# A change to a kernel

A Trainium2 kernel in raw Bass. Each change is traced through the code before it is run; then its result is given, and at the end why.

## The inputs

From the reference program:

~~~python
kernel_name = 'mk_recurrent_d4_jaxref_r8_d4bd1c'
~~~

The reference program's inputs, by name, type and shape:

~~~text
L0_attn_x: float32 [8, 512, 128]
L0_attn_w_attn: float32 [384, 128]
L0_attn_w_proj: float32 [128, 128]
L0_ffn_gate_w: float32 [16, 128]
L0_ffn_expert_bias: float32 [16]
L0_ffn_w_gate: float32 [16, 128, 128]
L0_ffn_w_up: float32 [16, 128, 128]
L0_ffn_w_down: float32 [16, 128, 128]
L0_ffn_shared_gate_w: float32 [128, 128]
L0_ffn_shared_up_w: float32 [128, 128]
L0_ffn_shared_down_w: float32 [128, 128]
L1_attn_qkv_w: float32 [128, 384]
L1_attn_qkv_b: float32 [384]
L1_attn_out_w: float32 [128, 128]
L1_attn_out_b: float32 [128]
L1_ffn_Wg: float32 [8, 128]
L1_ffn_W1: float32 [8, 128, 512]
L1_ffn_W2: float32 [8, 512, 128]
L2_attn_Wq: float32 [128, 128]
L2_attn_Wk: float32 [128, 128]
L2_attn_Wv: float32 [128, 128]
L2_attn_Wo: float32 [128, 128]
L2_attn_bo: float32 [128]
L2_ffn_W_fc: float32 [512, 128]
L2_ffn_ln_w: float32 [512]
L2_ffn_ln_b: float32 [512]
L2_ffn_W_proj: float32 [128, 512]
L3_attn_Wq: float32 [128, 128]
L3_attn_bq: float32 [128]
L3_attn_Wk: float32 [128, 128]
L3_attn_bk: float32 [128]
L3_attn_Wv: float32 [128, 128]
L3_attn_bv: float32 [128]
L3_attn_Wo: float32 [128, 128]
L3_attn_bo: float32 [128]
L3_ffn_router_w: float32 [8, 128]
L3_ffn_w1: float32 [8, 512, 128]
L3_ffn_b1: float32 [8, 512]
L3_ffn_w2: float32 [8, 128, 512]
L3_ffn_b2: float32 [8, 128]
~~~

## The kernel

This version passes the check below. Parts that the changes do not touch are left out, as marked.

~~~python
from contextlib import ExitStack
import numpy as np
import concourse.bass as bass
from concourse import mybir
F32 = mybir.dt.float32
F32R = mybir.dt.float32r
BF16 = mybir.dt.bfloat16
ALU = mybir.AluOpType
ACT = mybir.ActivationFunctionType
AX = mybir.AxisListType
P = 128
D = 128
B, T = 8, 512
NB = T // P
H, HD = 16, 8
# ... lines 16 to 30 left out
        self.sem, self.per = sems.new(name), per
    def now(self, b, n):
        return (b + 1) * self.per + n
# ... lines 34 to 49 left out
        dve.tensor_scalar(m["xn"][:, i, :], block_of(m["x"], k, i), m["mean_var"][:, i, 0:1],
                          m["rstd"][:, i:i + 1], ALU.subtract, ALU.mult).then_inc(s["xn"].sem, 1)
def prep_gpsimd(pool, s, m, k):
    pool.wait_ge(s["mean_var"].sem, s["mean_var"].now(k, NB))
    pool.sem_inc(m["passed"], 1)
    pool.tensor_scalar(m["var_eps"][:, :], m["mean_var"][:, :, 1], LN_EPS, 1.0, ALU.add,
                       ALU.mult).then_inc(s["var_eps"].sem, 1)
    pool.wait_ge(s["var_eps"].sem, s["var_eps"].now(k, 1))
    pool.tensor_tensor(m["rstd"][:, :], m["var_eps"][:, :], m["minus_half"][:, :],
                       ALU.pow).then_inc(s["rstd"].sem, 1)
def prep_tensor(pe, s, m, k, bank):
    pe.wait_ge(s["xn"].sem, s["xn"].now(k, NB))
# ... lines 62 to 74 stand in the diff
    m["stats"] = sb("stats", [P, NB, 6], F32)
    m["mean_var"] = sb("mean_var", [P, NB, 2], F32)
    m["var_eps"] = sb("var_eps", [P, NB], F32)
    m["rstd"] = sb("rstd", [P, NB], F32)
    m["xn"] = sb("xn", [P, NB, D], F32)
    m["xnT"] = sb("xnT", [P, T], F32)
    m["xnT_hi"] = sb("xnT_hi", [P, T], F32R)
    m["xnT_lo"] = sb("xnT_lo", [P, T], F32R)
def product3(pe, out, w_hi, w_lo, m):
    pe.matmul(out, w_hi, m["xnT_hi"][:, :], start=True, stop=False)
    pe.matmul(out, w_lo, m["xnT_hi"][:, :], start=False, stop=False)
    return pe.matmul(out, w_hi, m["xnT_lo"][:, :], start=False, stop=True)
# ... lines 87 to 90 left out
E8, FC = 8, 4
# ... lines 92 to 97 left out
def softmax_layer(nc, layer, g, d):
    power_law = layer == 3
    with ExitStack() as ctx:
# ... lines 101 to 105 left out
        NPIECE = E8 * FC * P // 512
        wup_hi = sb("wup_hi", [P, E8 * FC * P], F32R)
        wup_lo = sb("wup_lo", [P, E8 * FC * P], F32R)
        wdn = sb("wdn", [P, E8, FC, D], F32)
        wqk_hi = sb("wqk_hi", [P, 2, 4, P], F32R)
        wqk_lo = sb("wqk_lo", [P, 2, 4, P], F32R)
        wv = sb("wv", [P, D], F32)
# ... lines 113 to 117 left out
        b1 = sb("b1", [P, E8, FC], F32)
# ... lines 119 to 150 left out
        NH = len(range(E8 * FC))
        s = signals(sems, layer, **PREP, qk_ps=8, qk_hi=8, qk_lo=8, qm=16, v_ps=1,
# ... lines 153 to 156 left out
                    up=NH, hid=NH, dn=NH, y_mul=E8, y=E8 - 1, gate=1, upd=1, updT=1, x_new=1)
# ... lines 158 to 164 left out
        w_down = sems.new(f"w_down_{layer}")
        block = ctx.enter_context(nc.Block())
        bank = g["bank"]
        QK_SPLITS = 4
        small = [(wv, d["wv"]), (wo, d["wo"]), (wr, d["wr"]), (bqk, d["bqk"]), (bv, d["bv"]),
# ... lines 170 to 173 left out
        N_SPLIT = QK_SPLITS + NPIECE
        N_PIECES = N_SPLIT + E8 * P // 512
        def piece(n):
            if n < QK_SPLITS:
# ... lines 178 to 180 left out
            if n < N_SPLIT:
                c = slice((n - QK_SPLITS) * 512, (n - QK_SPLITS + 1) * 512)
                return wup_hi[:, c], wup_lo[:, c], d["wup"][:, c]
            c = slice((n - N_SPLIT) * 512, (n - N_SPLIT + 1) * 512)
            return select[:, :, :].rearrange("k e p -> k (e p)")[:, c], None, d["select"][:, c]
        def staged(n):
            src = piece(n)[2]
            return stage[n % len(stage)][0:src.shape[0], 0:src.shape[1]]
        @block.sync
        def _(sync):
            for x in s.values():
                sync.sem_inc(x.sem, x.per)
            for tile, src in small:
                sync.dma_start(tile[:], src).then_inc(w_small, 16)
            for n in range(N_PIECES):
# ... lines 196 to 203 stand in the diff
            prep_gpsimd(pool, s, m, 0)
            fills = [(k4[96:P, :, :].bitcast(F32), 1.0), (qm[96:P, :, :].bitcast(F32), 0.0),
                     (neg_max[:, :, :], 0.0), (c_t[:, :].bitcast(F32), 0.0), (lg[:, :, :], -3e38),
                     (two[:, :, :], -3e38), (probs[:, :, 896:1024], 0.0),
                     (vs[:, :, :, :, :].bitcast(F32), 0.0)]
            for par in range(2):
                for j in range(4):
                    c = 64 * (1 - par) + 16 * j
                    fills.append((vs[:, par, :, j, c:c + 16].bitcast(F32), 1.0))
            pool.wait_ge(s["rstd"].sem, s["rstd"].now(0, 1))
            for n, (tile, value) in enumerate(fills):
                if n:
                    pool.wait_ge(setup, n)
                pool.memset(tile, value).then_inc(setup, 1)
            with pool.Fori(0, B) as b:
                def masked(h):
                    gr = h // 4
                    pool.wait_ge(s["qk_lo"].sem, s["qk_lo"].now(b, 2 * gr + 1))
# ... lines 222 to 241 left out
                for gr in range(4):
                    for h in range(4 * gr, 4 * gr + 4):
                        masked_max(h)
                    for h in range(4 * gr + 7, 4 * gr + 11):
                        if 8 <= h < H:
                            pool.wait_ge(s["qm_max"].sem, s["qm_max"].now(b, 4 * gr + 4))
                            masked(h)
                pool.wait_ge(s["qm_max"].sem, s["qm_max"].now(b, 16))
                prep_gpsimd(pool, s, m, b + 1)
                pool.wait_ge(s["gate"].sem, s["gate"].now(b, 1))
                pool.wait_ge(s["updT"].sem, s["updT"].before(b, 1))
                pool.tensor_tensor(upd[:, :], gate[:, :], s_t[:, :], ALU.mult)\
                    .then_inc(s["upd"].sem, 1)
# ... lines 255 to 261 stand in the diff
            act.wait_ge(w_small, N_SMALL)
            act.wait_ge(w_lo, N_SPLIT)
            act.wait_ge(setup, SETUP)
            with act.Fori(0, B) as b:
                act.preload_act_table_set(EXP_LN)
                for n in range(8):
                    a, gr = n % 2, n // 2
                    act.wait_ge(s["qk_ps"].sem, s["qk_ps"].now(b, n + 1))
                    if n == 0:
                        act.wait_ge(s["qm"].sem, s["qm"].before(b, 16))
                        act.wait_ge(s["s_ps"].sem, s["s_ps"].before(b, 48))
                    out = (k4 if a else q4)[0:96, gr, :]
                    act.activation(out, bank[3 + n % 4][0:96, :], ACT.Identity,
                                   bias=bqk[0:96, a, gr:gr + 1]).then_inc(s["qk_hi"].sem, 1)
                def router_exp():
                    act.wait_ge(s["route"].sem, s["route"].now(b, 12))
                    act.activation(lg_exp[:, :, :], lg_rel[:, :, :], ACT.Exp)\
                        .then_inc(s["lg_exp"].sem, 1)
                def max_to_sbuf(gr):
                    act.wait_ge(s["maxT"].sem, s["maxT"].now(b, gr + 1))
                    act.activation(q4[96:112, gr, :], bank[5][96:112, :], ACT.Copy)\
                        .then_inc(s["max_t"].sem, 1)
                def exps(h):
# ... lines 285 to 293 left out
                    for k, (lo, end) in enumerate(HALVES):
# ... lines 295 to 300 left out
                        act.activation(p_hi[:, h % 2, lo:end], probs[:, h % 2, lo:end], ACT.Copy)\
                            .then_inc(s["p_hi"].sem, 1)
                def denominator(gr):
                    rows = slice(64, 128) if gr % 2 == 0 else slice(0, 64)
                    act.wait_ge(s["pv"].sem, s["pv"].now(b, 4 * gr + 4))
                    if gr >= 2:
                        act.wait_ge(s["o_t"].sem, s["o_t"].now(b, gr - 1))
                    else:
                        act.wait_ge(s["o_t"].sem, s["o_t"].before(b, gr + 3))
                    act.activation(den_inv[rows, :], bank[6 + gr % 2][rows, :], ACT.Ln)\
                        .then_inc(s["den_ln"].sem, 1)
                    act.wait_ge(s["den_ln"].sem, s["den_ln"].now(b, gr + 1))
# ... lines 313 to 321 stand in the diff
                        denominator(h // 4 - 1)
                denominator(3)
                def hidden(n):
                    e, f = n // FC, n % FC
                    act.wait_ge(s["up"].sem, s["up"].now(b, n + 1))
                    if n >= 3:
                        act.wait_ge(s["dn"].sem, s["dn"].now(b, n - 2))
                    else:
                        act.wait_ge(s["dn"].sem, s["dn"].before(b, NH - 2 + n))
                    act.activation(hid[:, n % 3, :], bank[n % 3][:, :],
                                   ACT.Gelu if power_law else ACT.Silu,
                                   bias=b1[:, e, f:f + 1] if power_law else 0.0)\
                        .then_inc(s["hid"].sem, 1)
                hidden(0)
                hidden(1)
                act.wait_ge(s["s_ps_out"].sem, s["s_ps_out"].now(b, 1))
                act.wait_ge(s["upd"].sem, s["upd"].before(b, 1))
                act.activation(s_t[:, :], bank[6][:, :], ACT.Identity, bias=bo[:, 0:1])\
                    .then_inc(s["s_t"].sem, 1)
                act.wait_ge(s["cT_ps"].sem, s["cT_ps"].now(b, 1))
                act.wait_ge(s["c_ps"].sem, s["c_ps"].before(b, E8))
# ... lines 343 to 348 stand in the diff
                    if e:
                        act.wait_ge(s["y_mul"].sem, s["y_mul"].now(b, e))
# ... lines 351 to 363 stand in the diff
                dve.wait_ge(w_hi, n + 1)
                hi, lo, _ = piece(n)
                dve.tensor_tensor(lo, staged(n), hi.bitcast(F32), ALU.subtract).then_inc(w_lo, 1)
            dve.wait_ge(w_hi, N_PIECES)
            with dve.Fori(0, B) as b:
                def values():
                    dve.wait_ge(s["v_ps"].sem, s["v_ps"].now(b, 1))
                    dve.wait_ge(s["vs"].sem, s["vs"].before(b, 8))
                    dve.tensor_tensor(v_f[:, :, :],
                                      bank[7][:, :].rearrange("p (i e) -> p i e", i=NB),
                                      bv[:, :].unsqueeze(1).to_broadcast([P, NB, D]), ALU.add)\
                        .then_inc(s["v_f"].sem, 1)
                def group_values(gr):
                    dve.wait_ge(s["v_f"].sem, s["v_f"].now(b, 1))
                    if gr >= 2:
                        dve.wait_ge(s["pv"].sem, s["pv"].now(b, 4 * (gr - 1)))
                    else:
                        dve.wait_ge(s["pv"].sem, s["pv"].before(b, 4 * (gr + 3)))
                    par = gr % 2
                    v = v_f[:, :, 32 * gr:32 * gr + 32].rearrange("p i (j e) -> p i j e", j=4)
                    def part(at):
                        t0 = vs[:, par, 0, 0, 64 * par + at:64 * par + at + HD]
                        return bass.AP(tensor=t0.tensor, offset=t0.offset,
                                       ap=[t0.ap[0], [4 * P, NB], [P + 16, 4], [1, HD]])
                    dve.tensor_copy(part(0), v).then_inc(s["vs"].sem, 1)
                    dve.wait_ge(s["vs"].sem, s["vs"].now(b, 2 * gr + 1))
                    dve.tensor_tensor(part(HD), v, part(0).bitcast(F32), ALU.subtract)\
                        .then_inc(s["vs"].sem, 1)
                def route(n):
                    dve.wait_ge(s["route"].sem, s["route"].now(b, n))
                def route_top():
                    dve.wait_ge(s["lg_ps"].sem, s["lg_ps"].now(b, 1))
                    dve.tensor_copy(lg[:, :, 0:E8],
                                    bank[7][:, 0:NB * E8].rearrange("p (i e) -> p i e", i=NB))\
                        .then_inc(s["route"].sem, 1)
                    route(1)
                    dve.sem_inc(m["passed"], 1)
                    for i in range(NB):
                        dve.max(top[:, i, :], lg[:, i, :]).then_inc(s["route"].sem, 1)
                    route(5)
                    dve.tensor_copy(two[:, :, 0:2], top[:, :, 0:2]).then_inc(s["route"].sem, 1)
                    route(6)
                    dve.sem_inc(m["passed"], 1)
                    for i in range(NB):
                        dve.match_replace(rest[:, i, :], two[:, i, :], lg[:, i, :], 3e38)\
                            .then_inc(s["route"].sem, 1)
                    route(10)
                    dve.tensor_tensor(chosen[:, :, :], rest[:, :, 0:E8], lg[:, :, 0:E8],
                                      ALU.not_equal).then_inc(s["route"].sem, 1)
                    dve.tensor_tensor(lg_rel[:, :, :], lg[:, :, 0:E8],
                                      top[:, :, 0:1].to_broadcast([P, NB, E8]), ALU.subtract)\
                        .then_inc(s["route"].sem, 1)
                def route_rest():
                    dve.wait_ge(s["lg_exp"].sem, s["lg_exp"].now(b, 1))
                    dve.tensor_tensor(c_raw[:, :, :], lg_exp[:, :, :], chosen[:, :, :], ALU.mult)\
                        .then_inc(s["route"].sem, 1)
                    route(13)
                    dve.tensor_reduce(c_sum[:, :], c_raw[:, :, :], AX.X, ALU.add)\
                        .then_inc(s["route"].sem, 1)
                    route(14)
                    dve.reciprocal(c_inv[:, :], c_sum[:, :]).then_inc(s["route"].sem, 1)
                    route(15)
                    dve.wait_ge(s["cT_ps"].sem, s["cT_ps"].before(b, 1))
                    dve.tensor_tensor(c_tok[:, :, :], c_raw[:, :, :],
                                      c_inv[:, :].unsqueeze(2).to_broadcast([P, NB, E8]),
                                      ALU.mult).then_inc(s["route"].sem, 1)
                for n in range(8):
                    a, gr = n % 2, n // 2
                    rows = slice(64, 96) if a == 0 else slice(32, 64)
                    tile = (k4 if a else q4)[:, gr, :]
                    dve.wait_ge(s["qk_hi"].sem, s["qk_hi"].now(b, n + 1))
                    dve.scalar_tensor_tensor(out=tile[rows, :], in0=bank[3 + n % 4][rows, :],
                                             scalar=bqk[rows, a, gr:gr + 1],
                                             in1=tile[rows, :].bitcast(F32), op0=ALU.add,
# ... lines 438 to 446 stand in the diff
                            dve.wait_ge(s["maxT"].sem, s["maxT"].now(b, h // 4))
                        else:
                            dve.wait_ge(s["maxT"].sem, s["maxT"].before(b, 4))
                    for k, i in enumerate(reversed(range(NB))):
                        bk, lo, n = MAX_AT[i]
                        ready = 4 * h + (k + 1 if k < 2 else 4)
                        dve.wait_ge(s["max_ps"].sem, s["max_ps"].now(b, ready))
                        dve.tensor_reduce(neg_max[:, i, 96 + h:97 + h], bank[bk][:, lo:lo + n],
                                          AX.X, ALU.max, negate=True)\
                            .then_inc(s["neg_max"].sem, 1)
                def normalise(gr):
                    num = slice(64, 128) if gr % 2 else slice(0, 64)
                    den = slice(0, 64) if gr % 2 else slice(64, 128)
                    dve.wait_ge(s["den_inv"].sem, s["den_inv"].now(b, gr + 1))
                    if gr == 0:
                        dve.wait_ge(s["s_ps_out"].sem, s["s_ps_out"].before(b, 1))
                    dve.tensor_tensor(o_t[num, gr // 2, :], bank[6 + gr % 2][num, :],
                                      den_inv[den, :], ALU.mult).then_inc(s["o_t"].sem, 1)
                def lower(h):
                    for k, (lo, end) in enumerate(HALVES):
                        dve.wait_ge(s["p_hi"].sem, s["p_hi"].now(b, 2 * h + k + 1))
                        dve.tensor_tensor(p_lo[:, h % 2, lo:end], probs[:, h % 2, lo:end],
                                          p_hi[:, h % 2, lo:end].bitcast(F32), ALU.subtract)\
# ... lines 470 to 477 stand in the diff
                    if h % 4 == 2 and h > 4:
                        normalise(h // 4 - 1)
                        if h // 4 < 3:
                            group_values(h // 4 + 1)
                normalise(3)
                dve.wait_ge(s["c_hi"].sem, s["c_hi"].now(b, 1))
                dve.tensor_tensor(c_t[32:32 + E8, :], bank[7][0:E8, :],
# ... lines 485 to 490 stand in the diff
                        dve.wait_ge(s["gate"].sem, s["gate"].before(b, 1))
                    elif e > 1:
                        dve.wait_ge(s["y"].sem, s["y"].now(b, e - 1))
                    out = y_one[:, :] if e else acc[:, :]
                    if power_law:
                        dve.scalar_tensor_tensor(out=out, in0=bank[3 + e % 2][:, :],
                                                 scalar=b2[:, e:e + 1], in1=c_all[:, :],
                                                 op0=ALU.add, op1=ALU.mult)\
                            .then_inc(s["y_mul"].sem, 1)
                    else:
                        dve.tensor_tensor(out, bank[3 + e % 2][:, :], c_all[:, :], ALU.mult)\
                            .then_inc(s["y_mul"].sem, 1)
                    if e:
                        dve.wait_ge(s["y_mul"].sem, s["y_mul"].now(b, e + 1))
                        dve.tensor_tensor(acc[:, :], acc[:, :], y_one[:, :], ALU.add)\
# ... lines 506 to 512 stand in the diff
                                  ALU.add).then_inc(s["x_new"].sem, 1)
        @block.tensor
        def _(pe):
            prep_tensor(pe, s, m, 0, bank[7])
            pe.wait_ge(w_small, N_SMALL)
            pe.wait_ge(setup, SETUP)
            pe.wait_ge(w_lo, N_SPLIT)
            pe.wait_ge(w_hi, N_PIECES)
            def queries_keys(k, n):
                a, gr = n % 2, n // 2
                if n >= 4:
                    pe.wait_ge(s["qk_lo"].sem, s["qk_lo"].now(k, n - 3))
                elif n < 2:
                    pe.wait_ge(s["y_mul"].sem, s["y_mul"].before(k, E8 - 1 + n))
                elif n == 2:
# ... lines 528 to 532 left out
            def first_queries_keys(k):
                pe.wait_ge(s["xnT_hi"].sem, s["xnT_hi"].now(k, 1))
                pe.wait_ge(s["xnT_lo"].sem, s["xnT_lo"].now(k, 1))
                for n in range(3):
                    queries_keys(k, n)
            first_queries_keys(0)
            with pe.Fori(0, B) as b:
                pe.wait_ge(s["xnT"].sem, s["xnT"].now(b, 1))
                def per_block(w, n, signal):
                    for i in range(NB):
                        last = pe.matmul(bank[7][:, i * n:(i + 1) * n],
                                         m["xnT"][:, i * P:(i + 1) * P], w, start=True, stop=True)
                    last.then_inc(s[signal].sem, 1)
# ... lines 546 to 557 stand in the diff
                            pe.wait_ge(s["max_t"].sem, s["max_t"].now(b, h // 4))
                        pe.matmul(bank[bk][:, lo:lo + n], qm[0:96, h % 8, i * P:(i + 1) * P],
                                  k4[0:96, gr, 0:n], start=True, stop=False)
                        last = pe.matmul(bank[bk][:, lo + i * P:lo + (i + 1) * P],
                                         g["ident_bf"][:, :], g["causal_q"][:, :],
                                         start=False, stop=True)
                        last.then_inc(s["max_ps"].sem, 1)
                def transpose_max(gr):
                    pe.wait_ge(s["neg_max"].sem, s["neg_max"].now(b, 16 * gr + 16))
                    for i in range(NB):
                        last = pe.transpose(bank[5][0:112, i * P:(i + 1) * P], neg_max[:, i, :],
                                            g["ident"][:, :])
                    last.then_inc(s["maxT"].sem, 1)
                def scores(h):
                    gr = h // 4
                    pe.wait_ge(s["qm_max"].sem, s["qm_max"].now(b, h + 1))
                    for c, blocks in enumerate([(0,), (1,), (3, 2)]):
                        if h:
                            pe.wait_ge(s["probs"].sem, s["probs"].now(b, 3 * (h - 1) + c + 1))
                        else:
                            pe.wait_ge(s["hid"].sem, s["hid"].before(b, NH))
# ... lines 579 to 597 left out
                def times_values(h):
                    gr, par = h // 4, h // 4 % 2
                    if h % 4 == 0:
                        pe.wait_ge(s["vs"].sem, s["vs"].now(b, 2 * gr + 2))
                        if gr == 0:
                            pe.wait_ge(s["qk_lo"].sem, s["qk_lo"].now(b, 8))
                        elif gr == 1:
                            pe.wait_ge(s["route"].sem, s["route"].now(b, 1))
                        else:
                            pe.wait_ge(s["o_t"].sem, s["o_t"].now(b, gr - 1))
                    for k, (kb, q0, at) in enumerate(PV_AT):
                        n = T - q0
                        pe.wait_ge(s["p_lo"].sem, s["p_lo"].now(b, 2 * h + 1 + k // 2))
                        pe.matmul(bank[6 + par][:, q0:T], vs[:, par, kb, h % 4, :],
                                  p_hi[:, h % 2, at:at + n], start=h % 4 == 0 and k == 0,
                                  stop=False)
                        last = pe.matmul(bank[6 + par][:, q0:T], vs[:, par, kb, h % 4, :],
# ... lines 615 to 624 stand in the diff
                    max_scores(h)
                transpose_max(0)
                max_scores(4)
                for h in range(H):
                    scores(h)
                    if h + AHEAD_MAX < H:
                        max_scores(h + AHEAD_MAX)
                    if h:
# ... lines 633 to 639 stand in the diff
                    else:
                        pe.wait_ge(s["probs"].sem, s["probs"].now(b, 48))
                    c = slice(n * P, (n + 1) * P)
# ... lines 643 to 649 stand in the diff
                pe.matmul(bank[6][:, :], wo[:, 1, :], o_t[:, 1, :], start=False, stop=True)\
                    .then_inc(s["s_ps_out"].sem, 1)
                pe.wait_ge(s["route"].sem, s["route"].now(b, 16))
                for i in range(NB):
                    last = pe.transpose(bank[7][0:E8, i * P:(i + 1) * P], c_tok[:, i, :],
                                        g["ident"][:, :])
                last.then_inc(s["cT_ps"].sem, 1)
                def down(n):
                    e, f = n // FC, n % FC
                    pe.wait_ge(s["hid"].sem, s["hid"].now(b, n + 1))
                    if n == 0:
                        pe.wait_ge(w_down, 16)
                    if f == 0 and e >= 2:
                        pe.wait_ge(s["y_mul"].sem, s["y_mul"].now(b, e - 1))
                    elif n == 0:
                        pe.wait_ge(s["neg_max"].sem, s["neg_max"].now(b, 64))
                    pe.matmul(bank[3 + e % 2][:, :], wdn[:, e, f, :], hid[:, n % 3, :],
                              start=(f == 0), stop=(f == FC - 1)).then_inc(s["dn"].sem, 1)
                def spread(e):
                    if e:
                        pe.wait_ge(s["c_all"].sem, s["c_all"].now(b, e))
                    else:
                        pe.wait_ge(s["c_lo"].sem, s["c_lo"].now(b, 1))
                        pe.wait_ge(s["max_t"].sem, s["max_t"].now(b, 4))
                    pe.matmul(bank[5][:, :], select[:, e, :], c_t[:, :], start=True, stop=True)\
                        .then_inc(s["c_ps"].sem, 1)
# ... lines 676 to 682 stand in the diff
                    if n == 20:
                        prep_tensor(pe, s, m, b + 1, bank[7])
                down(NH - 2)
                down(NH - 1)
                first_queries_keys(b + 1)
                pe.wait_ge(s["upd"].sem, s["upd"].now(b, 1))
                for i in range(NB):
                    last = pe.transpose(bank[6][:, i * P:(i + 1) * P], upd[:, i * P:(i + 1) * P],
                                        g["ident"][:, :])
                last.then_inc(s["updT"].sem, 1)
E16 = 16
ROUTE_SCALE = 2.826
# ... lines 695 to 699 left out
def linear_tiles(m, sb):
    m["e_qk"] = sb("e_qk", [P, 2, 2 * D], F32)
    m["phi"] = sb("phi", [P, 2, 2 * D], F32)
    m["v_one"] = sb("v_one", [P, 2, H, HW], F32)
    m["u"] = sb("u", [P, NB, H * UW], F32)
    m["u_sum"] = sb("u_sum", [P, 2, H * UW], F32)
    m["w"] = sb("w", [P, H * UW], F32)
    m["num"] = sb("num", [P, H, HW], F32)
    m["den"] = sb("den", [P, H], F32)
    m["den_inv"] = sb("den_inv", [P, H], F32)
# ... lines 710 to 716 left out
def linear_scalar(act, s, m, b, i, bank):
# ... lines 718 to 725 left out
    act.activation(m["v_one"][:, i % 2, :, 0:HD],
                   qkv[:, 2 * D:3 * D].rearrange("p (h e) -> p h e", h=H), ACT.Copy)\
# ... lines 728 to 742 left out
def linear_vector_phi(dve, s, m, b, i, bank):
# ... lines 744 to 756 left out
    phi_k = phi[:, D:2 * D].rearrange("p (h d) -> p h d", h=H)
    shape = [P, H, HD, HW]
    dve.tensor_tensor(m["u"][:, i, :].rearrange("p (h d e) -> p h d e", h=H, d=HD),
# ... lines 760 to 762 left out
def linear_vector_out(dve, s, m, b, i, psum, eps):
# ... lines 764 to 774 left out
    dve.tensor_reduce(m["num"][:, :, :],
                      m["w"][:, :].rearrange("p (h d e) -> p h e d", h=H, d=HD), AX.X, ALU.add)\
# ... lines 777 to 785 left out
    dve.tensor_tensor(m["o"][:, i, :].rearrange("p (h e) -> p h e", h=H), m["num"][:, :, 0:HD],
                      m["den_inv"][:, :].unsqueeze(2).to_broadcast([P, H, HD]), ALU.mult)\
        .then_inc(s["o"].sem, 1)
def linear_tensor_qkv(pe, s, m, b, i, bank):
    if i >= 2:
        pe.wait_ge(s["phi"].sem, s["phi"].now(b, i - 1))
    pe.matmul(bank[4 + i % 2][:, 0:3 * D], m["xnT"][:, i * P:(i + 1) * P], m["wqkv"][:, :],
# ... lines 793 to 807 left out
def linear_layer(nc, layer, g, d):
    moe = layer == 0
    with ExitStack() as ctx:
# ... lines 811 to 816 left out
        bank, psum = g["bank"], g["psum"]
        names = dict(PREP, **LIN)
        small = [(m["wqkv"], d["wqkv"]), (m["wo"], d["wo"])]
        if moe:
            NE = E16 + 1
            wup_hi = sb("wup_hi", [P, NE, 2, P], F32R)
            wup_lo = sb("wup_lo", [P, NE, 2, P], F32R)
            wdn = sb("wdn", [P, NE, D], F32)
# ... lines 825 to 847 left out
            names.update(lg_ps=1, lg_exp=1, route=16, cT_ps=1, c_hi=1, c_lo=1, up=NE, silu=NE,
# ... lines 849 to 853 left out
        else:
# ... lines 855 to 878 left out
            names.update(up=4, hid=4, mean_ps=1, cen=4, sq=4, var_ps=1, var_eps_t=1, rstd_t=1,
# ... lines 880 to 889 left out
        w_down = sems.new(f"w_down_{layer}")
# ... lines 891 to 893 left out
        def _(sync):
# ... lines 895 to 898 left out
            if moe:
                for n in range(N_PIECES):
# ... lines 901 to 904 left out
                    if n == 0:
                        sync.dma_start(wdn[:], d["wdn"]).then_inc(w_down, 16)
# ... lines 907 to 928 left out
                prep_gpsimd(pool, s, m, b + 1)
                if not moe:
                    pool.wait_ge(s["var_eps_t"].sem, s["var_eps_t"].now(b, 1))
                    pool.wait_ge(s["z"].sem, s["z"].before(b, 4))
                    pool.tensor_tensor(rstd_t[:, :], var_eps_t[:, :], m["minus_half"][:, :],
                                       ALU.pow).then_inc(s["rstd_t"].sem, 1)
                pool.wait_ge(s["gate"].sem, s["gate"].now(b, 1))
                pool.wait_ge(s["s_t"].sem, s["s_t"].now(b, 1))
                last_use = s["updT" if moe else "x_new"]
                pool.wait_ge(last_use.sem, last_use.before(b, 1))
                pool.tensor_tensor(m["upd"][:, :], m["gate"][:, :], m["s_t"][:, :], ALU.mult)\
                    .then_inc(s["upd"].sem, 1)
# ... lines 941 to 947 stand in the diff
                act.preload_act_table_set(EXP_LN)
                linear_scalar(act, s, m, b, 0, bank)
                linear_scalar(act, s, m, b, 1, bank)
                if moe:
                    act.wait_ge(s["lg_ps"].sem, s["lg_ps"].now(b, 1))
                    act.activation(lg_exp[:, :, :], bank[6][:, 0:NB * E16]
                                   .rearrange("p (i e) -> p i e", i=NB), ACT.Exp, scale=-1.0)\
                        .then_inc(s["lg_exp"].sem, 1)
                linear_scalar(act, s, m, b, 2, bank)
                linear_scalar(act, s, m, b, 3, bank)
                act.wait_ge(s["oT_ps"].sem, s["oT_ps"].now(b, 1))
                act.activation(m["oT"][:, :], bank[6][:, :], ACT.Copy).then_inc(s["oT"].sem, 1)
                if moe:
                    act.wait_ge(s["s_ps_out"].sem, s["s_ps_out"].now(b, 1))
                    act.wait_ge(s["upd"].sem, s["upd"].before(b, 1))
                    act.activation(m["s_t"][:, :], bank[5][:, :], ACT.Copy)\
# ... lines 964 to 966 left out
                    act.activation(c_t[0:E16, :], bank[7][0:E16, :], ACT.Copy)\
                        .then_inc(s["c_hi"].sem, 1)
                    for e in range(NE):
                        act.wait_ge(s["up"].sem, s["up"].now(b, e + 1))
# ... lines 971 to 976 left out
                        if e < E16:
# ... lines 978 to 982 left out
                            act.activation(c_all[:, e % 2, :], bank[5][:, :], ACT.Copy)\
                                .then_inc(s["c_all"].sem, 1)
                else:
                    for c in range(4):
                        act.wait_ge(s["up"].sem, s["up"].now(b, c + 1))
                        if c == 0:
                            act.wait_ge(s["cen"].sem, s["cen"].before(b, 4))
                        act.activation(hid[:, c, :], bank[c][:, :], ACT.Gelu)\
                            .then_inc(s["hid"].sem, 1)
                    for c in range(4):
                        act.wait_ge(s["cen"].sem, s["cen"].now(b, c + 1))
                        if c == 0:
# ... lines 995 to 1001 stand in the diff
                    act.activation(m["gate"][:, :], bank[4][:, :], ACT.Silu)\
                        .then_inc(s["gate"].sem, 1)
                else:
                    act.wait_ge(s["z"].sem, s["z"].now(b, 4))
                    act.activation(m["gate"][:, :], z[:, :, :].rearrange("p i d -> p (i d)"),
                                   ACT.Silu).then_inc(s["gate"].sem, 1)
        def router(dve, b):
            def route(n):
                dve.wait_ge(s["route"].sem, s["route"].now(b, n))
            def done(ins):
                ins.then_inc(s["route"].sem, 1)
# ... lines 1013 to 1043 left out
        def experts(dve, b):
# ... lines 1045 to 1047 left out
            for e in range(NE):
# ... lines 1049 to 1052 left out
                elif e == 0:
                    dve.wait_ge(s["hid"].sem, s["hid"].before(b, E16))
                elif e >= 2:
# ... lines 1056 to 1059 left out
                if not shared:
# ... lines 1061 to 1064 left out
                    elif e == 0:
# ... lines 1066 to 1112 left out
            prep_vector(dve, s, m, b + 1)
            dve.wait_ge(s["var_ps"].sem, s["var_ps"].now(b, 1))
            dve.wait_ge(s["rstd_t"].sem, s["rstd_t"].before(b, 1))
            dve.tensor_scalar(var_eps_t[:, :], bank[6][:, 0:NB], LN_EPS, None, ALU.add)\
                .then_inc(s["var_eps_t"].sem, 1)
            dve.wait_ge(s["dn"].sem, s["dn"].now(b, 1))
            dve.wait_ge(s["rstd_t"].sem, s["rstd_t"].now(b, 1))
            dve.wait_ge(s["gate"].sem, s["gate"].before(b, 1))
            for i in range(NB):
                dve.scalar_tensor_tensor(out=z[:, i, :], in0=bank[4][:, i * P:(i + 1) * P],
                                         scalar=rstd_t[:, i:i + 1], in1=ffn_bias[:, :],
                                         op0=ALU.mult, op1=ALU.add).then_inc(s["z"].sem, 1)
# ... lines 1125 to 1131 stand in the diff
                dve.tensor_copy(select[:, :, :].rearrange("k e p -> k (e p)"), select_raw[:, :])
            else:
                ternary_weights(dve)
            with dve.Fori(0, B) as b:
                linear_vector_phi(dve, s, m, b, 0, bank)
                linear_vector_phi(dve, s, m, b, 1, bank)
                if moe:
                    router(dve, b)
                for i in range(NB):
                    linear_vector_out(dve, s, m, b, i, psum, 1e-6 if moe else 1e-5)
                    if i + 2 < NB:
                        linear_vector_phi(dve, s, m, b, i + 2, bank)
                if moe:
# ... lines 1145 to 1151 stand in the diff
                dve.tensor_tensor(xb, xb, (bank[6] if moe else m["upd"])[:, :]
                                  .rearrange("p (i d) -> p i d", i=NB), ALU.add)\
                    .then_inc(s["x_new"].sem, 1)
        @block.tensor
        def _(pe):
            prep_tensor(pe, s, m, 0, bank[7])
            pe.wait_ge(w_small, N_SMALL)
            pe.wait_ge(setup, 2)
            if not moe:
                pe.wait_ge(ternary, 2)
                pe.matmul(bank[0][:, 0:2], g["ones"][:, :], abs_sum[:, :], start=True, stop=True)\
                    .then_inc(gamma_ps, 1)
# ... lines 1164 to 1169 left out
            with pe.Fori(0, B) as b:
                pe.wait_ge(s["xnT"].sem, s["xnT"].now(b, 1))
# ... lines 1172 to 1179 left out
                if moe:
                    pe.wait_ge(s["x_new"].sem, s["x_new"].before(b, 1))
                    for i in range(NB):
                        last = pe.matmul(bank[6][:, i * E16:(i + 1) * E16],
                                         m["xnT"][:, i * P:(i + 1) * P], wr[:, :],
# ... lines 1185 to 1213 left out
                pe.wait_ge(s["xnT_lo"].sem, s["xnT_lo"].now(b, 1))
                if moe:
# ... lines 1216 to 1221 left out
                    for e in range(NE + 1):
                        if e < NE:
# ... lines 1224 to 1228 left out
                            product3(pe, bank[2 * (e % 2) + 1][:, :], wup_hi[:, e, 1, :],
                                     wup_lo[:, e, 1, :], m).then_inc(s["up"].sem, 1)
# ... lines 1231 to 1238 left out
                        if e:
# ... lines 1240 to 1244 left out
                            if j == 0:
                                pe.wait_ge(w_down, 16)
                            pe.matmul(bank[4][:, :], wdn[:, j, :], hid[:, j % 2, :],
# ... lines 1248 to 1251 left out
                else:
                    pe.wait_ge(s["w"].sem, s["w"].now(b, NB))
                    for c in range(4):
                        pe.matmul(bank[c][:, :], wfc[:, c, :], m["xnT_hi"][:, :], start=True,
                                  stop=False)
                        pe.matmul(bank[c][:, :], wfc[:, c, :], m["xnT_lo"][:, :], start=False,
                                  stop=True).then_inc(s["up"].sem, 1)
# ... lines 1259 to 1289 left out
def constants():
    p = np.arange(P)
    head = np.zeros((P, H), np.float32)
    for h in range(H):
# ... lines 1294 to 1309 left out
def load_constants(nc, ctx, dram):
    def sb(name, shape, dt):
        return ctx.enter_context(nc.sbuf_tensor(name, shape, dt))
    psum = ctx.enter_context(nc.psum_tensor("psum", [P, 8, 512], F32))
# ... lines 1314 to 1320 left out
    g["head_mask"] = sb("head_mask", [P, H], F32)
# ... lines 1322 to 1386 left out
def lay_out(a):
# ... lines 1388 to 1401 left out
    up = np.concatenate([a["L0_ffn_w_up"], a["L0_ffn_shared_up_w"][None]])
    down = np.concatenate([a["L0_ffn_w_down"], a["L0_ffn_shared_down_w"][None]])
    r["l0_wup"] = c(np.stack([gate, up], 1).transpose(3, 0, 1, 2).reshape(D, -1))
# ... lines 1405 to 1414 left out
    r["l1_wdn"] = c(a["L1_ffn_W2"].reshape(E8, FC, P, D).transpose(2, 0, 1, 3))
# ... lines 1416 to 1428 left out
    r["l3_b1"] = c(a["L3_ffn_b1"].reshape(E8, FC, P).transpose(2, 0, 1))
    r["l3_wdn"] = c(a["L3_ffn_w2"].transpose(2, 0, 1).reshape(FC, P, E8, D).transpose(1, 2, 0, 3))
# ... lines 1431 to 1443 left out
~~~

## The check

Each version is built for the chip and then run in the instruction-level simulator with its race detector on. The run must end, and the outputs must be finite and agree with the reference within bounds. A version can fail by a data race, a semaphore race, a deadlock, NaN or inf, wrong values, a read of memory that it has not written, or a refusal by the build. The simulator fills memory that was never written with NaN and refuses most reads of bytes that still belong to an earlier tile. The race detector takes semaphore waits and drains, with what follows from them, as order. Queue order serves between TensorE's matmuls and transposes, except in the row-tile case below; on another engine it does not order a compute instruction's write after an earlier compute instruction's read, whatever the distance. It also counts as data races, when nothing orders them, two engines on one PSUM bank and 32-partition quadrant, reads included; two matmuls from different row tiles of one tiling mode into one bank and quadrant; and two Pool instructions in which different Q7 cores both read or both write the same 16 partitions, the cores being counted from each operand's start partition. A wait on an engine's compute instruction covers its earlier compute instructions. Most reads of SBUF or PSUM bytes last written under another tensor's name are refused, padding included.

## Change 1, to the kernel above

~~~diff
--- before.py
+++ after.py
@@ -62,13 +62,12 @@
     for i in range(NB):
         last = pe.transpose(bank[:, i * P:(i + 1) * P], m["xn"][:, i, :], m["ident"][:, :])
     last.then_inc(s["xnT_ps"].sem, 1)
-def prep_scalar(act, s, m, k, bank):
+def prep_scalar(act, s, m, k, bank, tile):
     act.wait_ge(s["xnT_ps"].sem, s["xnT_ps"].now(k, 1))
-    act.activation(m["xnT"][:, :], bank[:, :], ACT.Copy).then_inc(s["xnT"].sem, 1)
-    act.activation(m["xnT_hi"][:, :], bank[:, :], ACT.Copy).then_inc(s["xnT_hi"].sem, 1)
-def prep_vector_lo(dve, s, m, k, bank):
+    act.activation(m[tile][:, :], bank[:, :], ACT.Copy).then_inc(s[tile].sem, 1)
+def prep_vector_lo(dve, s, m, k):
     dve.wait_ge(s["xnT_hi"].sem, s["xnT_hi"].now(k, 1))
-    dve.tensor_tensor(m["xnT_lo"][:, :], bank[:, :], m["xnT_hi"][:, :].bitcast(F32),
+    dve.tensor_tensor(m["xnT_lo"][:, :], m["xnT"][:, :], m["xnT_hi"][:, :].bitcast(F32),
                       ALU.subtract).then_inc(s["xnT_lo"].sem, 1)
 PREP = dict(stats=NB, mean_var=NB, var_eps=1, rstd=1, xn=NB, xnT_ps=1, xnT=1, xnT_hi=1, xnT_lo=1)
 def prep_tiles(m, sb):
@@ -196,8 +195,7 @@
                 if n >= len(stage):
                     sync.wait_ge(w_lo, n - len(stage) + 1)
                 sync.dma_start(staged(n), piece(n)[2]).then_inc(w_stage[n % len(stage)], 16)
-                if n == QK_SPLITS:
-                    sync.dma_start(wdn[:], d["wdn"]).then_inc(w_down, 16)
+            sync.dma_start(wdn[:], d["wdn"]).then_inc(w_down, 16)
         SETUP = 8 + 8
         @block.gpsimd
         def _(pool):
@@ -255,7 +253,8 @@
         @block.scalar
         def _(act):
             act.preload_act_table_set(EXP_LN)
-            prep_scalar(act, s, m, 0, bank[7])
+            prep_scalar(act, s, m, 0, bank[7], "xnT")
+            prep_scalar(act, s, m, 0, bank[7], "xnT_hi")
             for n in range(N_PIECES):
                 act.wait_ge(w_stage[n % len(stage)], 16 * (n // len(stage) + 1))
                 act.activation(piece(n)[0], staged(n), ACT.Copy).then_inc(w_hi, 1)
@@ -313,9 +312,10 @@
                     act.activation(den_inv[rows, :], den_inv[rows, :], ACT.Exp, scale=-1.0)\
                         .then_inc(s["den_inv"].sem, 1)
                 max_to_sbuf(0)
-                router_exp()
                 for h in range(H):
                     exps(h)
+                    if h == 2:
+                        router_exp()
                     if h % 4 == 2 and h + 4 < H:
                         max_to_sbuf(h // 4 + 1)
                     if h % 4 == 1 and h > 4:
@@ -343,6 +343,11 @@
                 act.activation(c_t[0:E8, :], bank[7][0:E8, :], ACT.Copy).then_inc(s["c_hi"].sem, 1)
                 for e in range(E8):
                     for f in range(FC):
+                        if e * FC + f == NH - 3:
+                            prep_scalar(act, s, m, b + 1, bank[7], "xnT")
+                        if e * FC + f == NH - 1:
+                            act.wait_ge(s["up"].sem, s["up"].now(b, NH))
+                            prep_scalar(act, s, m, b + 1, bank[7], "xnT_hi")
                         if e or f >= 2:
                             hidden(e * FC + f)
                     act.wait_ge(s["c_ps"].sem, s["c_ps"].now(b, e + 1))
@@ -351,13 +356,12 @@
                     else:
                         act.wait_ge(s["y_mul"].sem, s["y_mul"].before(b, E8))
                     act.activation(c_all[:, :], bank[5][:, :], ACT.Copy).then_inc(s["c_all"].sem, 1)
-                prep_scalar(act, s, m, b + 1, bank[7])
                 act.wait_ge(s["y"].sem, s["y"].now(b, E8 - 1))
                 act.activation(gate[:, :], acc[:, :], ACT.Silu).then_inc(s["gate"].sem, 1)
         @block.vector
         def _(dve):
             prep_vector(dve, s, m, 0)
-            prep_vector_lo(dve, s, m, 0, bank[7])
+            prep_vector_lo(dve, s, m, 0)
             dve.wait_ge(w_small, N_SMALL)
             dve.wait_ge(setup, SETUP)
             for n in range(N_SPLIT):
@@ -438,9 +442,6 @@
                                              op1=ALU.subtract).then_inc(s["qk_lo"].sem, 1)
                     if n == 3:
                         values()
-                group_values(0)
-                group_values(1)
-                route_top()
                 def neg_maxima(h):
                     if h % 4 == 0:
                         if h:
@@ -470,8 +471,13 @@
                             .then_inc(s["p_lo"].sem, 1)
                 for h in range(AHEAD_MAX):
                     neg_maxima(h)
-                route_rest()
+                group_values(0)
+                group_values(1)
                 for h in range(H):
+                    if h == 1:
+                        route_top()
+                    if h == 4:
+                        route_rest()
                     if h + AHEAD_MAX < H:
                         neg_maxima(h + AHEAD_MAX)
                     lower(h)
@@ -485,6 +491,8 @@
                                   c_t[0:E8, :].bitcast(F32), ALU.subtract)\
                     .then_inc(s["c_lo"].sem, 1)
                 for e in range(E8):
+                    if e == E8 - 1:
+                        prep_vector_lo(dve, s, m, b + 1)
                     dve.wait_ge(s["dn"].sem, s["dn"].now(b, FC * (e + 1)))
                     dve.wait_ge(s["c_all"].sem, s["c_all"].now(b, e + 1))
                     if e == 0:
@@ -506,7 +514,6 @@
                             .then_inc(s["y"].sem, 1)
                     if e == 2:
                         prep_vector(dve, s, m, b + 1)
-                prep_vector_lo(dve, s, m, b + 1, bank[7])
                 dve.wait_ge(s["updT"].sem, s["updT"].now(b, 1))
                 xb = g["x"][:, bass.ds(b * NB, NB), :]
                 dve.tensor_tensor(xb, xb, bank[6][:, :].rearrange("p (i d) -> p i d", i=NB),
@@ -546,12 +553,12 @@
                 def max_scores(h):
                     gr = h // 4
                     pe.wait_ge(s["qm"].sem, s["qm"].now(b, h + 1))
-                    if h == 0:
-                        pe.wait_ge(s["qk_lo"].sem, s["qk_lo"].now(b, 8))
                     for k, i in enumerate(reversed(range(NB))):
                         bk, lo, n = MAX_AT[i]
                         n = max(n, 256)
-                        if h and k < 3:
+                        if h == 0 and k < 3:
+                            pe.wait_ge(s["qk_lo"].sem, s["qk_lo"].now(b, 5 + k))
+                        elif k < 3:
                             pe.wait_ge(s["neg_max"].sem,
                                        s["neg_max"].now(b, 4 * (h - 1) + (k + 1 if k < 2 else 4)))
                         if h and h % 4 == 0 and k == 2:
@@ -615,10 +622,9 @@
                                          p_lo[:, h % 2, at:at + n], start=False,
                                          stop=h % 4 == 3 and k == 3)
                     last.then_inc(s["pv"].sem, 1)
+                per_block(wv[:, :], D, "v_ps")
                 for n in range(3, 8):
                     queries_keys(b, n)
-                    if n == 3:
-                        per_block(wv[:, :], D, "v_ps")
                 pe.wait_ge(s["v_f"].sem, s["v_f"].now(b, 1))
                 per_block(wr[:, :], E8, "lg_ps")
                 for h in range(4):
@@ -633,7 +639,6 @@
                         times_values(h - 1)
                     if h % 4 == 2 and h + 4 < H:
                         transpose_max(h // 4 + 1)
-                times_values(H - 1)
                 def up(n):
                     if n >= 3:
                         pe.wait_ge(s["hid"].sem, s["hid"].now(b, n - 2))
@@ -643,7 +648,9 @@
                     product3(pe, bank[n % 3][:, :], wup_hi[:, c], wup_lo[:, c], m)\
                         .then_inc(s["up"].sem, 1)
                 AHEAD = 3
-                for n in range(AHEAD):
+                up(0)
+                times_values(H - 1)
+                for n in range(1, AHEAD):
                     up(n)
                 pe.wait_ge(s["o_t"].sem, s["o_t"].now(b, 4))
                 pe.matmul(bank[6][:, :], wo[:, 0, :], o_t[:, 0, :], start=True, stop=False)
@@ -676,7 +683,7 @@
                 for n in range(NH):
                     if n >= AHEAD:
                         up(n)
-                    if n % FC == 2:
+                    if n % FC == 3:
                         spread(n // FC)
                     if n >= 2:
                         down(n - 2)
@@ -941,7 +948,8 @@
         @block.scalar
         def _(act):
             act.preload_act_table_set(EXP_LN)
-            prep_scalar(act, s, m, 0, bank[7])
+            prep_scalar(act, s, m, 0, bank[7], "xnT")
+            prep_scalar(act, s, m, 0, bank[7], "xnT_hi")
             act.wait_ge(w_small, N_SMALL)
             act.wait_ge(setup, 2)
             with act.Fori(0, B) as b:
@@ -995,7 +1003,8 @@
                             act.wait_ge(s["var_ps"].sem, s["var_ps"].before(b, 1))
                         act.activation(sq[:, c, :], cen[:, c, :], ACT.Square)\
                             .then_inc(s["sq"].sem, 1)
-                prep_scalar(act, s, m, b + 1, bank[7])
+                prep_scalar(act, s, m, b + 1, bank[7], "xnT")
+                prep_scalar(act, s, m, b + 1, bank[7], "xnT_hi")
                 act.wait_ge(s["upd"].sem, s["upd"].before(b, 1))
                 if moe:
                     act.wait_ge(s["dn"].sem, s["dn"].now(b, NE))
@@ -1125,7 +1134,7 @@
         @block.vector
         def _(dve):
             prep_vector(dve, s, m, 0)
-            prep_vector_lo(dve, s, m, 0, bank[7])
+            prep_vector_lo(dve, s, m, 0)
             dve.wait_ge(w_small, N_SMALL)
             dve.wait_ge(setup, 2)
             if moe:
@@ -1145,7 +1154,7 @@
                     experts(dve, b)
                 else:
                     normed(dve, b)
-                prep_vector_lo(dve, s, m, b + 1, bank[7])
+                prep_vector_lo(dve, s, m, b + 1)
                 update = s["updT" if moe else "upd"]
                 dve.wait_ge(update.sem, update.now(b, 1))
                 xb = g["x"][:, bass.ds(b * NB, NB), :]
~~~

### Trace

1. The diff, hunk by hunk.
- `prep_scalar` takes a tile name and makes one copy per call. `prep_vector_lo` reads SBUF `xnT` instead of PSUM bank 7.
- The sync queue issues the `wdn` DMA after all pieces (semaphore `w_down`).
- ACT: the prologue makes two calls; `router_exp` moves after `exps(2)`; the b+1 copies move to n = NH-3 = 29 and n = NH-1 = 31, with a wait `up` = 32.
- DVE: `group_values`, `route_top` and `route_rest` move later; `prep_vector_lo(b + 1)` moves to the start of e = 7.
- PE: `max_scores(0)` waits `qk_lo` at 5, 6, 7 by k; `v_ps` comes before `queries_keys(3)`; `up(0)` comes before `times_values(15)`; `spread` moves from n%4 == 2 to n%4 == 3.
- The linear layers get the same helper signatures.

2. `xnT_lo` reads `m["xnT"]` but waits only for `xnT_hi`. Is `xnT` written by then? Both copies are ACT compute instructions, `xnT` first in every pair of calls, and a wait on an engine's compute instruction covers its earlier compute instructions. The operands are two F32-sized SBUF tiles over partitions 0 to 127, so both start in the same quadrant. The values are the same as before, since `xnT` is a plain copy of bank 7.

3. May ACT overwrite `xnT` for b+1 at n = 29? Old readers are the PE `per_block` matmuls and now DVE's `xnT_lo` of iteration b. ACT waits `xnT_ps` now(b+1,1). PE issues those transposes after n = 20, behind both `per_block` calls and behind `pe.wait_ge(s["xnT_lo"].sem, s["xnT_lo"].now(k, 1))` of `first_queries_keys(b)`. In the linear layers the printed `xnT_lo` wait of iteration b on PE does the same job. Both readers are ordered.

4. `xnT_hi` at n = 31 and `xnT_lo` at e = 7 overwrite tiles that the up projections read. ACT waits `up` now(b,32), whose increment sits on the third matmul of `product3`, the one reading `xnT_lo`. DVE's write waits for the new `xnT_hi`, hence transitively for all 32. The added wait is what makes the early copy sound.

5. Can that wait hang? PE at n = 31 runs `up(31)`, needing `hid` 29, which is `hidden(28)`; ACT issues that before 29. PE at n = 30 runs `down(28)`, needing `y_mul` 6; DVE reaches it from `dn` 24 and `c_all` 6, both earlier. ACT's `hidden(30)` needs `dn` 28 (`down(27)`, n = 29) and `up` 31. For n = 29, `xnT_ps` needs `xn` from DVE's `prep_vector` after e = 2, and Pool's `rstd` after `qm_max` 16; neither depends on ACT beyond `c_all(2)`. DVE at e = 7 waits for `xnT_hi`, while ACT before it needs nothing of DVE past `y_mul` 6. No cycle.

6. Bank 7 between n = 20 and the next iteration: PE wrote the transposes after `spread(0)` had waited `c_lo`, so the old DVE and ACT readers were finished. ACT reads it at 29 and 31. The next writer is `per_block(wv..., "v_ps")`, now earlier. Is ACT's second read finished? `first_queries_keys(b+1)` waited `xnT_hi` and `xnT_lo` before the loop edge, and the same holds before the loop for b = 0. DVE no longer touches the bank there.

7. `spread(e)` at n = 4e+3. First trip: `up(3)` waits `hid` 1, then `spread(0)` waits `c_lo` and `max_t`. ACT runs `hidden(2)` (`up` 3), `hidden(3)` (`up` 4, `dn` 1 from n = 2), then waits `c_ps` 1. Middle, e = 3, n = 15: it needs `c_all` 3, which needs `y_mul` 2, from `dn` 8 at n = 9. Last, n = 31: it needs `c_all` 7, which needs `y_mul` 6. ACT asks `c_ps` e+1 only after `hidden(4e+3)`, which itself needs `up(4e+3)`, issued just before the spread. It runs through.

8. The router moves. `lg_ps` stays in bank 7 until `route_top` at h = 1. PE's next bank 7 write is `times_values(4)`, guarded by `pe.wait_ge(s["route"].sem, s["route"].now(b, 1))`. ACT's `router_exp` after `exps(2)` needs `route` 12, which DVE produces at h = 1 before `neg_maxima(6)` and `lower(1)`; `exps(2)` needs nothing from DVE beyond h = 1 that is printed. `max_to_sbuf(1)` comes after it and needs `maxT` 2, from `neg_maxima(7)` at h = 2. DVE then wants `max_scores(8)` at h = 3, needing `max_t` 2, which ACT can give. `route_rest` at h = 4 needs `lg_exp`, issued before `exps(3)`. The route buffers are still separated by the `route(n)` waits, which cover earlier DVE reads.

9. `group_values` after `neg_maxima(0..4)`. `max_scores` for h 0 to 4 and `transpose_max(0)` need `qk_lo`, `neg_max`, `qm` and `max_t`, none from `vs`. PE asks `vs` first in `times_values(0)` at h = 1, after `max_scores(6)`, which needs `neg_maxima(5)`; DVE issues that at h = 0. Ordered.

10. `max_scores(0)`: does 5, 6, 7 suffice in place of 8? `qk_lo` counts 5, 6, 7 free banks 3, 4, 5 (`bank[3 + n % 4]`, n = 4, 5, 6). `MAX_AT` is left out. The printed `max_t` wait at k = 2 guards `bank[5]`, read by `max_to_sbuf`, and the shared count 4 for k ≥ 2 fits k = 2 and 3 sharing that bank. Banks 3 and 4 for k = 0 and 1 fit, though the order cannot be read. The data need only group 0 of `k4`, final at count 2. Bank 6 (count 8) is first taken by `times_values(0)`, which keeps its own wait for 8. For h ≥ 1, `neg_max` follows every `qk_lo` in DVE's waits' coverage.

11. `up(0)` before `times_values(15)`: it waits `probs` 48. Could `exps(15)` need `times_values(15)`? Its buffer `h % 2` was last used by head 13, whose product PE issued at h = 14. The remaining guard lines of `exps` are left out. `denominator(3)` waits `pv` 16 only after `exps(15)`. Bank 0 differs from banks 6 and 7, so the open accumulation group is untouched.

12. `wdn` loads last; `down(0)` still waits `w_down` 16, and the piece waits on the sync queue do not depend on `wdn`. The linear layers issue the two copies back to back as before.

13. Weighing: no fault follows from the printed lines. The riskiest access is the early overwrite of `xnT_hi` and `xnT_lo`, closed by `act.wait_ge(s["up"].sem, s["up"].now(b, NH))`. The residual doubt is the order of `MAX_AT` banks against counts 5 and 6, which would give a bank race if reversed. The forecast is a pass.

Verdict before the run: it passes the check (chance of passing: 86 in 100).

### Result

The version passed the check.

## Why change 1 passed

A near version failed with a data race:

~~~text
PsumBankConflict: PSUM bank conflict (core 0): DVE READ(psum) and the earlier Activation READ(psum) both use PSUM bank 7, partitions 0-31, and nothing orders them: the earlier instruction is Activation instruction #10 and engine DVE is only synchronized with Activation instructions through #9.
Prior Instruction I-332 : ACT Activation wait:S[xnT_ps_0]>=2 out=[dt.float32@xnT_0_set:[[512, 128], [1, 512]]] in=[dt.float32@psum_set+3584:[[4096, 128], [1, 512]], 0, 1, 0] func=ActivationFunctionType.Copy  update:S[xnT_0]++1
[cut]
~~~

From that version to this one (the hunks that bear on the fault; 8 others are left out):

~~~diff
--- before.py
+++ after.py
@@ -66,7 +66,7 @@
     act.wait_ge(s["xnT_ps"].sem, s["xnT_ps"].now(k, 1))
     act.activation(m[tile][:, :], bank[:, :], ACT.Copy).then_inc(s[tile].sem, 1)
-def prep_vector_lo(dve, s, m, k, bank):
+def prep_vector_lo(dve, s, m, k):
     dve.wait_ge(s["xnT_hi"].sem, s["xnT_hi"].now(k, 1))
-    dve.tensor_tensor(m["xnT_lo"][:, :], bank[:, :], m["xnT_hi"][:, :].bitcast(F32),
+    dve.tensor_tensor(m["xnT_lo"][:, :], m["xnT"][:, :], m["xnT_hi"][:, :].bitcast(F32),
                       ALU.subtract).then_inc(s["xnT_lo"].sem, 1)
 PREP = dict(stats=NB, mean_var=NB, var_eps=1, rstd=1, xn=NB, xnT_ps=1, xnT=1, xnT_hi=1, xnT_lo=1)
@@ -948,6 +949,6 @@
         def _(act):
             act.preload_act_table_set(EXP_LN)
+            prep_scalar(act, s, m, 0, bank[7], "xnT")
             prep_scalar(act, s, m, 0, bank[7], "xnT_hi")
-            prep_scalar(act, s, m, 0, bank[7], "xnT")
             act.wait_ge(w_small, N_SMALL)
             act.wait_ge(setup, 2)
@@ -1134,5 +1135,5 @@
         def _(dve):
             prep_vector(dve, s, m, 0)
-            prep_vector_lo(dve, s, m, 0, bank[7])
+            prep_vector_lo(dve, s, m, 0)
             dve.wait_ge(w_small, N_SMALL)
             dve.wait_ge(setup, 2)
~~~

The easiest place to break was bank 7 while ACT copies it to `xnT` and `xnT_hi`, since DVE computes `xnT_lo` after a wait on `xnT_hi` alone.

In the near version the linear layers, before their loop, copied `xnT_hi` first and `xnT` second, and `prep_vector_lo` still read `bank[:, :]`. I-332 writes `xnT_0` from bank 7 with `S[xnT_ps_0]>=2`. With `per` 1, `now(0, 1)` is 2, so this is the copy before layer 0's loop. It is Activation #10, while DVE was synchronized only through #9, likely the `xnT_hi` copy. The DVE reader is not named; likely it is the `tensor_tensor` of `prep_vector_lo`.

The rule stands in the message and in the Trainium skill's PSUM page: two engines on one bank and quadrant collide, reads included.

Here `prep_scalar(act, s, m, 0, bank[7], "xnT")` precedes the `xnT_hi` call, so the wait on `xnT_hi` covers both copies, and DVE reads `m["xnT"][:, :]`, leaving the transposes that PE wrote in the bank for ACT alone to read. That SBUF read needs the order too: with `xnT` second, DVE could read it before it was written (not run). The kernel before the change also copied `xnT` first, so its bank read was covered.

In the softmax loop the early overwrite of `xnT_hi` is held by `act.wait_ge(s["up"].sem, s["up"].now(b, NH))`.

On a chip. No chip run of this version is shown, and a pass in the simulator leaves that open.

The trace in hindsight. The forecast was right. Step 2 decided it: `xnT` comes first in every pair, so the wait on `xnT_hi` covers it; step 6 adds that DVE no longer touches bank 7 there. 

Step 10 leaned on the left-out `MAX_AT`, and steps 8 and 9 on an `AHEAD_MAX` of 5 that is only implied by the printed loops. Step 11 named the left-out guards of `exps` but could not check them, and step 3 took the place of the linear layers' next `prep_tensor` as given. The pass settles the doubt over counts 5 and 6: no bank conflict was reported.

To carry over. When one helper's two reads of a PSUM bank are split or reordered, check that another engine's single wait names the later read, or that the other engine reads an SBUF copy whose write that wait covers.
